# A change to a kernel

A Trainium2 kernel in raw Bass. Each change is traced through the code before it is run; then its result is given, and at the end why.

## The inputs

From the reference program:

~~~python
kernel_name = 'mk_decoder_postln_d2_seqx_r4_8726a9'
~~~

The reference program's inputs, by name, type and shape:

~~~text
x: float32 [4, 512, 256]
ctx_768: float32 [4, 64, 192]
mask_BxS2_bk0: bool [4, 64]
mask_BxS_bf1: bool [4, 512]
mask_BxS2_bf1: bool [4, 64]
L0_attn_W_qkv: float32 [256, 768]
L0_attn_b_qkv: float32 [768]
L0_attn_W_out: float32 [256, 256]
L0_attn_b_out: float32 [256]
L0_xattn_ln_x_g: float32 [192]
L0_xattn_ln_x_b: float32 [192]
L0_xattn_ln_l_g: float32 [256]
L0_xattn_ln_l_b: float32 [256]
L0_xattn_qn_g: float32 [64]
L0_xattn_kn_g: float32 [64]
L0_xattn_Wq: float32 [256, 256]
L0_xattn_Wkv: float32 [512, 192]
L0_xattn_Wlkv: float32 [512, 256]
L0_xattn_Wo: float32 [256, 256]
L0_xattn_bo: float32 [256]
L0_ffn_Wr: float32 [256, 8]
L0_ffn_W1: float32 [8, 256, 1024]
L0_ffn_W2: float32 [8, 1024, 256]
L1_attn_Wq: float32 [256, 1024]
L1_attn_Wk: float32 [256, 1024]
L1_attn_Wv: float32 [256, 1024]
L1_attn_pre_proj: float32 [16, 16]
L1_attn_post_proj: float32 [16, 16]
L1_attn_mem_k: float32 [16, 16, 64]
L1_attn_mem_v: float32 [16, 16, 64]
L1_attn_Wo: float32 [1024, 256]
L1_attn_bo: float32 [256]
L1_xattn_Wq: float32 [256, 128]
L1_xattn_Wk: float32 [192, 128]
L1_xattn_Wv: float32 [192, 256]
L1_xattn_W_film_in: float32 [256, 512]
L1_xattn_b_film_in: float32 [512]
L1_xattn_W_film_out: float32 [256, 512]
L1_xattn_b_film_out: float32 [512]
L1_xattn_g_norm_in: float32 [256]
L1_xattn_b_norm_in: float32 [256]
L1_xattn_g_norm_out: float32 [256]
L1_xattn_b_norm_out: float32 [256]
L1_xattn_g_ffn: float32 [256]
L1_xattn_b_ffn: float32 [256]
L1_xattn_W1: float32 [256, 1024]
L1_xattn_b1: float32 [1024]
L1_xattn_W2: float32 [1024, 256]
L1_xattn_b2: float32 [256]
L1_xattn_log_dt: float32 [256]
L1_xattn_A_re: float32 [256, 64]
L1_xattn_A_im: float32 [256, 64]
L1_xattn_C_re: float32 [256, 64]
L1_xattn_C_im: float32 [256, 64]
L1_xattn_D_skip: float32 [256]
L1_xattn_mod_gate: float32 []
L1_ffn_router_w: float32 [256, 64]
L1_ffn_router_b: float32 [64]
L1_ffn_w1: float32 [64, 256, 64]
L1_ffn_b1: float32 [64, 64]
L1_ffn_w2: float32 [64, 64, 256]
L1_ffn_b2: float32 [64, 256]
L1_ffn_sw1: float32 [2, 256, 512]
L1_ffn_sb1: float32 [2, 512]
L1_ffn_sw2: float32 [2, 512, 256]
L1_ffn_sb2: float32 [2, 256]
~~~

## The kernel

This version passes the check below. Parts that the changes do not touch are left out, as marked.

~~~python
from contextlib import ExitStack
import numpy as np
import concourse.bass as bass
from concourse import mybir
F32 = mybir.dt.float32
I32 = mybir.dt.int32
U8 = mybir.dt.uint8
ACT = mybir.ActivationFunctionType
ALU = mybir.AluOpType
AX = mybir.AxisListType
P = 128
B, S, D = 4, 512, 256
# ... lines 13 to 18 stand in the diff
        self.nc, self.dram = nc, dram
# ... lines 20 to 32 stand in the diff
    def ps(name, shape):
        return ctx.enter_context(nc.psum_tensor(f"{tag}_{name}", shape, F32))
    def sem(name):
        return ctx.enter_context(nc.semaphore(f"{tag}_{name}"))
    return sb, ps, sem
def turn_semaphores(nc, ctx, tag):
    taken = []
    def sem(name):
        taken.append(ctx.enter_context(nc.semaphore(f"{tag}_{name}")))
        return taken[-1]
# ... lines 43 to 47 left out
def recycle(nc):
    free = sorted(nc.released_uncleared_semaphores)
# ... lines 50 to 56 left out
def load_inputs(nc, G):
    with ExitStack() as ctx:
        sb, ps, sem = buffers(nc, ctx, "ld")
        loaded = sem("loaded")
        with nc.Block() as block:
            @block.sync
            def _(sp):
                sp.dma_start(G.ident[:], G.dram["c_ident"]).then_inc(loaded, 16)
                for b in range(B):
                    sp.dma_start(G.x[:, b * NT:(b + 1) * NT, :],
                                 G.dram["x"][b].rearrange("(t p) d -> p t d", p=P)).then_inc(loaded, 16)
                sp.wait_ge(loaded, 16 * (B + 1))
def chain(eng, sem):
    count = [0]
    def step(ins):
        count[0] += 1
        ins.then_inc(sem, 1)
        eng.wait_ge(sem, count[0])
    return step
def norm_stage(nc, G, tag, add=True, norm=True, turn=True, store=None, src=None, dst=None, gain=None):
    src = G.x if src is None else src
    dst = G.x if dst is None else dst
    with ExitStack() as ctx:
        sb, ps, sem = buffers(nc, ctx, tag)
        stats = sb("stats", [P, TT, 6])
        mv = G.mv
        std = sb("std", [P, TT])
        rstd = sb("rstd", [P, TT])
        gb = sb("gb", [P, 2, KD])
        pT = [ps(f"pT{i}", [P, NT, P]) for i in range(2)]
        moments_ready, std_ready, x_ready = sem("moments_ready"), sem("std_ready"), sem("x_ready")
        turned, copied, dve_steps, stored = sem("turned"), sem("copied"), sem("dve_steps"), sem("stored")
        loaded = sem("loaded")
# ... lines 90 to 93 left out
                def _(sp):
                    with nc.allow_non_contiguous_dma(reason="a gain's features onto partitions"):
                        for i, v in enumerate(gain):
                            sp.dma_start(gb[:, i, :], v.rearrange("(k p) -> p k", p=P)).then_inc(loaded, 16)
# ... lines 98 to 151 left out
                def _(sp):
                    for b in range(B):
                        sp.wait_ge(x_ready, sums + (b + 1) * NT)
                        sp.dma_start(store[b].rearrange("(t p) d -> p t d", p=P),
                                     dst[:, b * NT:(b + 1) * NT, :]).then_inc(stored, 16)
                    sp.wait_ge(stored, 16 * B)
# ... lines 158 to 161 left out
        sb, ps, sem = buffers(nc, ctx, "a0")
# ... lines 163 to 166 left out
        ones = sb("ones", [1, P])
# ... lines 168 to 178 left out
        py = [ps(f"py{i}", [P, D]) for i in range(2)]
        loaded = sem("loaded")
# ... lines 181 to 183 left out
        turned, cT_ready, y_full, y_done, dve_steps = sem("turned"), sem("cT_ready"), sem("y_full"), sem("y_done"), sem("dve_steps")
        one = sem("one")
# ... lines 186 to 188 left out
            def _(sp):
                sp.dma_start(w[:], d["L0_attn_W_qkv"].rearrange("(k p) n -> p k n", p=P)).then_inc(loaded, 16)
                sp.dma_start(bias[:], d["L0_attn_b_qkv"].rearrange("(a n) -> a n", a=1)).then_inc(loaded, 16)
                sp.dma_start(wo[:], d["L0_attn_W_out"].rearrange("(k p) n -> p k n", p=P)).then_inc(loaded, 16)
                sp.dma_start(bo[:], d["L0_attn_b_out"].rearrange("(a n) -> a n", a=1)).then_inc(loaded, 16)
# ... lines 194 to 206 left out
                def turn(i):
                    pe.wait_ge(cx_ready, i + 1)
                    if i >= 2:
                        pe.wait_ge(cT_ready, i - 1)
                    for k in range(KD):
                        ins = pe.transpose(pc[i % 2][:, k, :], cx[:, i % 2, k * P:(k + 1) * P], G.ident[:])
                    ins.then_inc(turned, 1)
# ... lines 214 to 333 left out
C, DC = 64, 192
PC = DC // 2
def context_stage(nc, G):
    with ExitStack() as ctx:
        sb, ps, sem = buffers(nc, ctx, "cx")
        raw = sb("raw", [C, B, DC])
        nrm = sb("nrm", [C, B, DC])
        stats = sb("stats", [C, B, 6])
        mv = sb("mv", [C, B, 2])
        std = sb("std", [C, B])
        gb = sb("gb", [PC, 2, 2])
        pT = [ps(f"pT{i}", [PC, 2, B, C]) for i in range(2)]
        loaded, moments, rooted, normed, turned, dve_steps = (
            sem("loaded"), sem("moments"), sem("rooted"), sem("normed"), sem("turned"), sem("dve_steps"))
# ... lines 348 to 350 left out
            def _(sp):
                sp.dma_start(raw[:], d["ctx_768"].rearrange("b c d -> c b d")).then_inc(loaded, 16)
                with nc.allow_non_contiguous_dma(reason="a gain's features onto partitions"):
                    sp.dma_start(gb[:, 0, :], d["L0_xattn_ln_x_g"].rearrange("(k p) -> p k", p=PC)).then_inc(loaded, 16)
                    sp.dma_start(gb[:, 1, :], d["L0_xattn_ln_x_b"].rearrange("(k p) -> p k", p=PC)).then_inc(loaded, 16)
# ... lines 356 to 373 left out
            def _(act):
                act.wait_ge(moments, 1)
                act.activation(std[:], std[:], ACT.Sqrt).then_inc(rooted, 1)
                act.wait_ge(turned, 1)
                act.copy(G.ctxT[:], pT[0][:].rearrange("p k b c -> p k (b c)"))
                act.wait_ge(turned, 2)
                for k in range(2):
                    act.activation(G.ctxnT[:, k, :], pT[1][:, k].rearrange("p b c -> p (b c)"), ACT.Identity,
                                   bias=gb[:, 1, k:k + 1], scale=gb[:, 0, k:k + 1])
            @block.tensor
            def _(pe):
                pe.wait_ge(loaded, 48)
                for i, src in enumerate((raw, nrm)):
                    if i == 1:
                        pe.wait_ge(normed, 1)
                    for k in range(2):
                        for b in range(B):
                            ins = pe.transpose(pT[i][:, k, b, :], src[:, b, k * PC:(k + 1) * PC], G.ident[0:C, 0:C])
                    ins.then_inc(turned, 1)
# ... lines 393 to 397 left out
        sbo, _, _ = buffers(nc, outer, "x0o")
# ... lines 399 to 406 left out
        sb, ps, sem = buffers(nc, ctx, "xp")
# ... lines 408 to 417 left out
        pT = [ps(f"pT{i}", [P, 4, P]) for i in range(3)]
        loaded, gained = sem("loaded"), sem("gained")
        qk_full, v_full, squared, summed = sem("qk_full"), sem("v_full"), sem("squared"), sem("summed")
        rooted, scaled, turned, stored, v_stored, dve_steps = (
            sem("rooted"), sem("scaled"), sem("turned"), sem("stored"), sem("v_stored"), sem("dve_steps"))
        d = G.dram
        N = TT + B
# ... lines 425 to 466 left out
                def turn(i):
                    n, h0 = part(i)
                    pe.wait_ge(scaled, i + 1)
                    if i >= 3:
                        pe.wait_ge(stored, i - 2)
                    for c in range(h0 // 2, 4):
                        ins = pe.transpose(pT[i % 3][:, c, 0:n],
                                           qk[0:n, i % 2, 2 * c:2 * c + 2, :].rearrange("p h c -> p (h c)"),
                                           G.ident[0:n, 0:n])
                    ins.then_inc(turned, 1)
# ... lines 477 to 494 left out
                def root(i):
                    n, h0 = part(i)
                    act.wait_ge(summed, i + 1)
                    if i >= 2:
                        act.wait_ge(scaled, i - 1)
                    act.activation(rms[0:n, i % 2, h0:], ss[0:n, i % 2, h0:], ACT.Sqrt, scale=1.0 / DX
                                   ).then_inc(rooted, 1)
# ... lines 502 to 552 left out
def cross_attend(nc, G, qT, kT, v, vc):
    with ExitStack() as ctx:
        sb, ps, sem = buffers(nc, ctx, "xa")
# ... lines 556 to 559 left out
        pick = sb("pick", [P, P])
# ... lines 561 to 567 left out
        pT = [ps(f"pT{i}", [P, NT, P]) for i in range(2)]
        misc = ps("misc", [P, 512])
        pC, py = misc[0:C, 0:2 * P].rearrange("p (a q) -> p a q", a=2), misc[:, D:2 * D]
        pO = ps("pO", [P, S])
        loaded, hidden, scored, maxed, exped = sem("loaded"), sem("hidden"), sem("scored"), sem("maxed"), sem("exped")
        normed, turned, pcopied, o_full, o_read = (
            sem("normed"), sem("turned"), sem("pcopied"), sem("o_full"), sem("o_read"))
        y_full, y_done, dve_steps = sem("y_full"), sem("y_done"), sem("dve_steps")
        d = G.dram
        PAIRS = B * HX2
        STEPS = PAIRS * NT
# ... lines 579 to 585 left out
        with nc.Block() as block:
            @block.sync
            def _(sp):
                sp.dma_start(wo[:], d["L0_xattn_WoT"].rearrange("(k p) n -> p k n", p=P)).then_inc(loaded, 16)
                sp.dma_start(bo[:], d["L0_xattn_bo"].partition_broadcast(P)).then_inc(loaded, 16)
                sp.dma_start(mask[:], d["mask_BxS2_bk0"].rearrange("b c -> (b c)").partition_broadcast(P)
                             ).then_inc(loaded, 16)
                sp.dma_start(pick[:], d["c_pick"]).then_inc(loaded, 16)
# ... lines 594 to 663 left out
            def _(act):
                def exps(s):
                    for a in range(2):
# ... lines 667 to 669 left out
                        act.activation(probs[:, s % 2, a, :], sc[a][:, 0:KEYS], ACT.Exp, bias=negmax[:, s % 2, a:a + 1],
                                       scale=1.0, accum_out=den[:, s % 2, a:a + 1]).then_inc(exped, 1)
                def copies(s):
                    p, t = s // NT, s % NT
                    if t == 0 and p >= 2:
                        act.wait_ge(o_full, p - 1)
                    cols = slice(t * P, (t + 1) * P)
                    for a in range(2):
                        act.wait_ge(turned, 3 * s + a + 1)
                        act.copy(pT_sb[:, p % 2, a, :, cols], pT[a][:]).then_inc(pcopied, 1)
                    act.wait_ge(turned, 3 * s + 3)
                    act.copy(pC_sb[:, p % 2, :, cols], pC).then_inc(pcopied, 1)
# ... lines 682 to 695 left out
            def _(dve):
# ... lines 697 to 700 left out
                dve.tensor_scalar(hide[:], hide[:], 1.0, 1e30, ALU.subtract, ALU.mult).then_inc(hidden, 1)
# ... lines 702 to 714 left out
                for s in range(-1, STEPS + 2 * NT):
                    if 0 <= s < STEPS:
                        normalise(s)
                    if out_of(s):
                        b, t = out_of(s)
                        dve.wait_ge(y_full, b * NT + t + 1)
                        dve.tensor_tensor(G.branch[:, b * NT + t, :], py, bo[:], ALU.add).then_inc(y_done, 1)
# ... lines 722 to 725 left out
        G.ctxnT = ctx.enter_context(nc.sbuf_tensor("ctxnT", [PC, 2, B * C], F32))
        context_stage(nc, G)
        l0_cross_body(nc, G)
def l0_cross_body(nc, G):
    norm_stage(nc, G, "nl", add=False, dst=G.branch,
               gain=(G.dram["L0_xattn_ln_l_g"], G.dram["L0_xattn_ln_l_b"]))
    l0_cross_attention(nc, G)
# ... lines 733 to 739 stand in the diff
            def _(pool):
                pool.memset(blank[:], 0.0).then_inc(blanked, 1)
# ... lines 742 to 749 stand in the diff
            def _(sp):
                sp.wait_ge(cleared, 16)
NS = 64
LO, HI = 32, 16
MAGIC = 1.5 * 2 ** 23
TWO_PI = 6.283185
CHUNKS = 8
CW = D // CHUNKS
class ConvolutionKernel:
    def __init__(self, nc, G, ctx):
        sb, ps, sem = buffers(nc, ctx, "sk")
        self.nc, self.G = nc, G
# ... lines 762 to 767 left out
        self.whole = sb("whole", [P, CW, LO + 2 * HI])
        self.grow = sb("grow", [P, CW, LO + HI])
        self.V = sb("V", [P, D, LO])
        self.U = G.branch[:].rearrange("p t d -> p (t d)").rearrange("p (d n) -> p d n", n=HI)
        angle, whole, grow = (x[:].rearrange("p c n -> p (c n)") for x in (self.angle, self.whole, self.grow))
# ... lines 773 to 775 left out
        self.loaded, self.dve_steps = sem("loaded"), sem("dve_steps")
        self.exp_in, self.exp_out = sem("exp_in"), sem("exp_out")
        self.sin_in, self.sin_out = sem("sin_in"), sem("sin_out")
        self.steps = [0]
    def load(self, sp):
        d = self.G.dram
        for n, to in self.par.items():
# ... lines 783 to 790 left out
    def step(self, dve, ins):
        self.steps[0] += 1
        ins.then_inc(self.dve_steps, 1)
        dve.wait_ge(self.dve_steps, self.steps[0])
# ... lines 795 to 808 left out
        def step(ins):
            self.step(dve, ins)
# ... lines 811 to 856 left out
    def column(self, x, n, c):
        return x[:, c * CW:(c + 1) * CW].unsqueeze(2).to_broadcast([P, CW, n])
    def row(self, x, n):
# ... lines 860 to 865 stand in the diff
            dve.tensor_tensor(grow[:, :, 0:LO], self.column(self.ar, LO, c), self.row(self.low, LO), mult)
            dve.tensor_tensor(grow[:, :, LO:LO + HI], self.column(self.ar, HI, c), self.row(self.high, HI), mult
                              ).then_inc(self.exp_in, 1)
            dve.tensor_tensor(angle[:, :, self.LOW], self.column(self.tau, LO, c), self.row(self.low, LO), mult)
# ... lines 870 to 876 left out
        elif k == 2:
            self.step(dve, dve.tensor_scalar(whole[:], angle[:], MAGIC, MAGIC, ALU.add, ALU.subtract))
            dve.tensor_tensor(angle[:], angle[:], whole[:], ALU.subtract).then_inc(self.sin_in, 1)
# ... lines 880 to 893 left out
    def waves(self, act, c):
        act.wait_ge(self.sin_in, c + 2)
        act.activation(self.angle[:], self.angle[:], ACT.Sin, scale=TWO_PI).then_inc(self.sin_out, 1)
E0, F0 = 8, 1024
TOP0 = 2
class RoutedTokens:
    def __init__(self, sb, w1_loaded):
        self.gates = sb("gates", [P, TOP0, TT])
        self.slot = sb("slot", [P, TOP0, TT], I32)
        self.expert = sb("expert", [1, SLOTS], I32)
        self.w1 = sb("w1", [P, E0, KD, F0])
        self.w1_loaded = w1_loaded
def l0_route(nc, G, R, K):
# ... lines 907 to 912 stand in the diff
        place = sb("place", [1, SLOTS])
        lg = sb("lg", [P, TT, E0])
# ... lines 915 to 917 left out
        eq = sb("eq", [P, TT, E0, E0])
        chosen = sb("chosen", [P, TT, E0])
        PAD = TT // 2
        run = [sb(f"run{i}", [P, PAD + TT, E0]) for i in range(2)]
# ... lines 922 to 925 left out
        slot = sb("slot", [P, TOP0, TT])
# ... lines 927 to 931 left out
        loaded, full, shifted, exped, dve_steps = sem("loaded"), sem("full"), sem("shifted"), sem("exped"), sem("dve_steps")
        padded, counted, ranked = sem("padded"), sem("counted"), sem("ranked")
        d = G.dram
# ... lines 935 to 940 stand in the diff
                sp.dma_start(place[:], d["c_place"].rearrange("(a n) -> a n", a=1)).then_inc(loaded, 16)
                K.load(sp)
                for e_ in range(E0):
                    sp.dma_start(R.w1[:, e_], d["L0_ffn_W1"][e_].rearrange("(k p) f -> p k f", p=P)
                                 ).then_inc(R.w1_loaded, 16)
            @block.gpsimd
            def _(pool):
                pool.memset(ones[:], 1.0).then_inc(padded, 1)
                for x in run:
                    pool.memset(x[:, 0:PAD, :], 0.0).then_inc(padded, 1)
                for x in tiles:
# ... lines 952 to 958 stand in the diff
                                        start=(k == 0), stop=(k == KD - 1))
# ... lines 960 to 966 left out
                pe.matmul(out, ones[:], runs[:, (PAD - 1) * E0:(PAD + TT - 1) * E0], start=False, stop=True
                          ).then_inc(counted, 1)
            @block.scalar
# ... lines 970 to 981 stand in the diff
                                  ).then_inc(shifted, 1)
                dve.wait_ge(shifted, 1)
                this, other = lg[:].unsqueeze(3).to_broadcast(four), lg[:].unsqueeze(2).to_broadcast(four)
# ... lines 985 to 1024 left out
                step(dve.tensor_scalar(expert[:], expert[:], float(E0 - 1), None, ALU.min))
                dve.tensor_copy(R.expert[:], expert[:])
                for n in range(TOP0):
# ... lines 1028 to 1034 stand in the diff
    with ExitStack() as outer:
# ... lines 1036 to 1062 stand in the diff
        FT = F0 // P
        HF = FT // 2
        w2 = sb("w2", [P, 2, FT, D])
        xs = sb("xs", [P, 3, D])
        xsT = sb("xsT", [P, 2, KD, P])
        ys = sb("ys", [P, 3, D])
        flat = G.xT[:].rearrange("p k n -> p (k n)")
        h = [flat[:, i * F0:(i + 1) * F0] for i in range(2)]
        hT = [flat[:, (2 + i) * F0:(3 + i) * F0].rearrange("p (f q) -> p f q", f=FT) for i in range(2)]
        px = ps("px", [P, KD, P])
# ... lines 1073 to 1081 stand in the diff
            @block.sync
            def _(sp):
# ... lines 1084 to 1102 stand in the diff
                    if j + 3 < SLOTS:
# ... lines 1104 to 1112 stand in the diff
                def turn_rows(j):
                    pe.wait_ge(xs_loaded[j % 3], 16 * (j // 3 + 1))
                    if j >= 1:
                        pe.wait_ge(x_ready, j)
# ... lines 1117 to 1119 left out
                def hidden(j):
                    e = pe.value_load(R.expert[0:1, j:j + 1], min_val=0, max_val=E0 - 1)
                    pe.wait_ge(x_ready, j + 1)
# ... lines 1123 to 1138 left out
                def out(j):
                    pe.wait_ge(w2_loaded[j % 2], 16 * (j // 2 + 1))
                    if j >= 2:
                        pe.wait_ge(y_done, j - 1)
                    for f in range(FT):
                        if f % HF == 0:
                            pe.wait_ge(hT_ready, 2 * j + f // HF + 1)
# ... lines 1146 to 1151 stand in the diff
                for j in range(SLOTS):
                    turn_hidden(j)
# ... lines 1154 to 1159 stand in the diff
            def _(act):
                def rows(j):
                    act.wait_ge(x_turned, j + 1)
                    if j >= 2:
                        act.wait_ge(h_full, 2 * (j - 1))
                    act.copy(xsT[:, j % 2], px[:]).then_inc(x_ready, 1)
# ... lines 1166 to 1170 left out
                        act.activation(h[j % 2][:, half * 512:half * 512 + 512], ph[half][:], ACT.Relu).then_inc(h_done, 1)
                def result(j):
# ... lines 1173 to 1179 stand in the diff
                for j in range(SLOTS):
                    if j + 1 < SLOTS:
# ... lines 1182 to 1191 left out
            def _(dve):
                for j in range(SLOTS):
                    if j >= 2:
                        dve.wait_ge(y_full, j - 1)
# ... lines 1196 to 1201 stand in the diff
INNER1 = H1 * DH1
MEM = 16
# ... lines 1204 to 1267 left out
        sb, ps, sem = buffers(nc, ctx, "a1")
# ... lines 1269 to 1271 left out
        ones = sb("ones", [1, P])
        bo = sb("bo", [1, D])
        cut = sb("cut", [P, R8])
# ... lines 1275 to 1283 left out
        stage = sb("stage", [P, 2, 2 * KEYS1])
        rows = sb("rows", [P, 4, KEYS1])
# ... lines 1286 to 1299 left out
        loaded, mk_loaded, w_loaded, wk_loaded = sem("loaded"), sem("mk_loaded"), sem("w_loaded"), sem("wk_loaded")
# ... lines 1301 to 1307 left out
        dve_steps, found, compared, masked, inverted = (
            sem("dve_steps"), sem("found"), sem("compared"), sem("masked"), sem("inverted"))
        d = G.dram
        scale = DH1 ** -0.5
# ... lines 1312 to 1351 left out
                def keep(u):
                    _, n, j = u
                    b, i = l1_group(n)
                    wd = MEM + (i + 1) * P
                    x = first_unit[u]
                    sp.wait_ge(sc_read, fills_to(u))
                    sp.dma_start(G.l1_scores[b][i].rearrange("q (j a) w -> j q (a w)", a=2)[j],
                                 stage[:, x % 2, 0:2 * wd]).then_inc(stage_out[x % 2], 16)
# ... lines 1360 to 1771 left out
HV, DV = 4, 32
TOPV = 32
FR = 512
FT = FR // P
UNITS = TT // 2
def l1_modulated(nc, G):
    with ExitStack() as ctx:
        sb, ps, sem = buffers(nc, ctx, "lm")
# ... lines 1780 to 1784 left out
        keep = sb("keep", [P, TT])
        hide = sb("hide", [1, B, HV, C])
        ones = sb("ones", [1, P])
# ... lines 1788 to 1798 left out
        root = sb("root", [P, TT])
# ... lines 1800 to 1802 left out
        gate = sb("gate", [P, 1])
        skip = sb("skip", [P, D])
        dft = sb("dft", [P, NT, 2 * FR])
# ... lines 1806 to 1815 left out
        pf = [ps(f"pf{i}", [P, 512]) for i in range(2)]
# ... lines 1817 to 1819 left out
        hidden, spread_ready, rooted, again_ready = (
            sem("hidden"), sem("spread_ready"), sem("rooted"), sem("again_ready"))
        cleared, lone, bias_row = sem("cleared"), sem("lone"), sem("bias_row")
# ... lines 1823 to 1827 left out
        skipped, o_full, o_read, dve_steps = sem("skipped"), sem("o_full"), sem("o_read"), sem("dve_steps")
        d = G.dram
        scale = DV ** -0.5
# ... lines 1831 to 1840 left out
        with nc.Block() as block:
# ... lines 1842 to 2101 left out
            def _(dve):
# ... lines 2103 to 2107 left out
                def step(ins):
                    dve.wait_ge(dve_steps, mark(ins))
# ... lines 2110 to 2177 left out
                dve.tensor_scalar(again[:], again[:], EPS, None, ALU.add).then_inc(spread_ready, 1)
                dve.memset(ones[:], 1.0).then_inc(hidden, 1)
                dve.wait_ge(rooted, 1)
                dve.reciprocal(again[:], root[:]).then_inc(again_ready, 1)
# ... lines 2182 to 2209 left out
                for m in range(FT):
                    product(B - 1, m)
                for j in range(NT):
# ... lines 2213 to 2283 stand in the diff
def constants():
    query = np.arange(P)[:, None] // H1
    key = np.arange(R8)[None, :]
    turns = (np.arange(S)[:, None] * (2 * np.arange(FR)[None, :] + 1) % (4 * FR)) / (4 * FR)
    dft = np.concatenate([np.cos(2 * np.pi * turns), -np.sin(2 * np.pi * turns)], 1)
    real = (np.arange(P) < NS)[:, None]
    phase = np.where(real, 0.25, 0.0).astype(np.float32)
# ... lines 2291 to 2297 stand in the diff
            "c_inv": (dft.T / FR).astype(np.float32).copy(),
            "c_cut8": np.where(key > query, HIDE, 0).astype(np.float32)}
PAIRS, SHARED = E1 // 2, ES * FS // P
ITEMS = SHARED + PAIRS
FK = 4 * D // P
def l1_tail(nc, G, store):
    with ExitStack() as ctx:
        sb, ps, sem = buffers(nc, ctx, "tl")
# ... lines 2306 to 2311 left out
        stats = sb("stats", [P, TT, 6])
        mv = sb("mv", [P, TT, 2])
        std = sb("std", [P, TT])
        rstd = sb("rstd", [P, TT])
# ... lines 2316 to 2331 left out
        gate = sb("gate", [P, 4, S])
# ... lines 2333 to 2335 left out
        py = [ps(f"py{i}", [P, S]) for i in range(NT)]
        pT = [ps(f"pT{i}", [P, S]) for i in range(2)]
        mlp_in, expert_in, w2_in = sem("mlp_in"), sem("expert_in"), [sem(f"w2_in{i}") for i in range(2)]
        gain_in, small_in = sem("gain_in"), sem("small_in")
        moments, rooted, h_ready, x_ready = sem("moments"), sem("rooted"), sem("h_ready"), sem("x_ready")
        t_full, act_read, dve_read = sem("t_full"), sem("act_read"), sem("dve_read")
        h_full, h_done, y_full, y_read = sem("h_full"), sem("h_done"), sem("y_full"), sem("y_read")
        biased, shifted, exped, weighed = sem("biased"), sem("shifted"), sem("exped"), sem("weighed")
        cw_ready, kept, gate_in, ready, used = (
            sem("cw_ready"), sem("kept"), [sem(f"gate_in{i}") for i in range(4)], sem("ready"), sem("used"))
        ones, dve_steps, stored = sem("ones"), sem("dve_steps"), sem("stored")
# ... lines 2347 to 2365 left out
        with nc.Block() as block:
# ... lines 2367 to 2395 left out
                def keep(b):
                    sp.wait_ge(cw_ready, b + 1)
                    sp.dma_start(G.l1_gates[b], cw[0:E1, b * S:(b + 1) * S]).then_inc(kept, 16)
# ... lines 2399 to 2421 left out
            def _(pool):
                pool.memset(cw[E1:, :], 1.0).then_inc(ones, 1)
                pool.wait_ge(ones, 1)
                pool.wait_ge(small_in, 16 * 9)
                for b in range(B):
                    pool.wait_ge(h_ready, NT * (b + 1))
                    x = G.branch[:, tiles(b), :]
                    pool.tensor_tensor(x, x, bm2[:].unsqueeze(1).to_broadcast([P, NT, D]), ALU.add).then_inc(biased, 1)
# ... lines 2430 to 2553 left out
                def root(kind, b):
                    at = ROOTS.index((kind, b))
                    r = slice(NT, TT) if (kind, b) == ("nf", 1) else tiles(b)
                    act.wait_ge(moments, at + 1)
                    act.activation(std[:, r], rstd[:, r], ACT.Sqrt).then_inc(rooted, 1)
# ... lines 2559 to 2629 left out
            def _(dve):
# ... lines 2631 to 2701 left out
                def weighted(x):
# ... lines 2703 to 2707 left out
                    dve.tensor_tensor(hT[:, r % 3, :], act_out[:, x % 3, :], gate[:, r % 4, :], ALU.mult).then_inc(ready, 1)
# ... lines 2709 to 2742 left out
                normal_x("out", B - 1)
def build(nc, dram, out):
# ... lines 2745 to 2752 stand in the diff
        load_inputs(nc, G)
        norm_stage(nc, G, "n0", add=False, norm=False)
# ... lines 2755 to 2761 stand in the diff
def kernel(**inputs):
    import concourse.bacc as bacc
    from concourse.bass_utils import run_bass_kernel_spmd
    nc = bacc.Bacc("TRN2", target_bir_lowering=False, num_devices=1)
    arrays, dram = {}, {}
# ... lines 2767 to 2776 left out
    for name, a in (given | constants()).items():
        a = a.reshape(1) if a.ndim == 0 else a
        arrays[f"in_{name}"] = a
        dram[name] = nc.dram_tensor(f"in_{name}", a.shape, U8 if a.dtype == np.bool_ else mybir.dt.from_np(a.dtype), kind="ExternalInput").ap()
# ... lines 2781 to 2784 left out
~~~

## The check

Each version is built for the chip and then run in the instruction-level simulator with its race detector on. The run must end, and the outputs must be finite and agree with the reference within bounds. A version can fail by a data race, a semaphore race, a deadlock, NaN or inf, wrong values, a read of memory that it has not written, or a refusal by the build. The simulator fills memory that was never written with NaN and refuses most reads of bytes that still belong to an earlier tile.

## Change 1, to the kernel above

~~~diff
--- before.py
+++ after.py
@@ -13,6 +13,7 @@
 NT = S // P
 TT = B * NT
 KD = D // P
+ROW = D + 2
 EPS = 1e-5
 class Shared:
     def __init__(self, nc, ctx, dram):
@@ -20,13 +21,15 @@
         def sb(name, shape):
             return ctx.enter_context(nc.sbuf_tensor(name, shape, F32))
         self.x = sb("x", [P, TT, D])
-        self.branch = sb("branch", [P, TT, D])
+        room = sb("branch", [P, TT * ROW])
+        self.branch = room[:, 0:TT * D].rearrange("p (t d) -> p t d", t=TT)
+        self.packed = room[:].rearrange("p (t w) -> p t w", t=TT)
         self.xT = sb("xT", [P, KD, B * S])
         self.ident = sb("ident", [P, P])
         self.mv = sb("mv", [P, TT, 2])
         self.ctxT = ctx.enter_context(nc.sbuf_tensor("ctxT", [PC, 2, B * C], F32))
-        self.scattered = ctx.enter_context(nc.semaphore("scattered"))
-        self.fetched = [ctx.enter_context(nc.semaphore(f"fetched{b}")) for b in range(B)]
+        self.scattered = [ctx.enter_context(nc.semaphore(f"scattered{i}")) for i in range(B + 1)]
+        self.returned = [ctx.enter_context(nc.semaphore(f"returned{i}")) for i in range(3)]
 def buffers(nc, ctx, tag):
     def sb(name, shape, dt=F32):
         return ctx.enter_context(nc.sbuf_tensor(f"{tag}_{name}", shape, dt))
@@ -733,7 +736,7 @@
 def cleared_attention(nc, G):
     with ExitStack() as ctx:
         sb, ps, sem = buffers(nc, ctx, "z0")
-        blank = sb("blank", [P, D])
+        blank = sb("blank", [P, ROW])
         blanked, cleared = sem("blanked"), sem("cleared")
         with nc.Block() as block:
             @block.gpsimd
@@ -742,8 +745,11 @@
             @block.sync
             def _(sp):
                 sp.wait_ge(blanked, 1)
+                with nc.allow_non_contiguous_dma(reason="one number for each partition"):
+                    sp.dma_start(blank[:, D:D + 1], G.dram["c_rows"][:, TT:TT + 1]).then_inc(blanked, 16)
+                sp.wait_ge(blanked, 17)
                 sp.dma_start(G.sorted_x.rearrange("(j p) d -> p j d", p=P),
-                             blank[:].unsqueeze(1).to_broadcast([P, SLOTS, D])).then_inc(cleared, 16)
+                             blank[:].unsqueeze(1).to_broadcast([P, SLOTS, ROW])).then_inc(cleared, 16)
         l0_attention(nc, G)
         with nc.Block() as block:
             @block.sync
@@ -860,6 +866,7 @@
         return x[:].unsqueeze(1).to_broadcast([P, CW, n])
     LOW, COS, SIN = slice(0, LO), slice(LO, LO + HI), slice(LO + HI, LO + 2 * HI)
     PIECES = 4
+    STEPS = 7
     def piece(self, dve, c, k):
         angle, whole, grow, mult = self.angle, self.whole, self.grow, ALU.mult
         if k == 0:
@@ -907,6 +914,7 @@
     with ExitStack() as ctx:
         sb, ps, sem = buffers(nc, ctx, "r0")
         wr = sb("wr", [P, KD, E0])
+        rows = sb("rows", [P, TT])
         below = sb("below", [P, E0, E0])
         before = sb("before", [P, P])
         ones = sb("ones", [P, P])
@@ -935,6 +943,7 @@
         with nc.Block() as block:
             @block.sync
             def _(sp):
+                sp.dma_start(rows[:], d["c_rows"][:, 0:TT]).then_inc(loaded, 16)
                 sp.dma_start(wr[:], d["L0_ffn_Wr"].rearrange("(k p) n -> p k n", p=P)).then_inc(loaded, 16)
                 sp.dma_start(below[:], d["c_below"].partition_broadcast(P)).then_inc(loaded, 16)
                 sp.dma_start(before[:], d["c_before"]).then_inc(loaded, 16)
@@ -952,7 +961,7 @@
                     pool.memset(x[:, 0:E0 // 2], 0.0).then_inc(padded, 1)
             @block.tensor
             def _(pe):
-                pe.wait_ge(loaded, 64)
+                pe.wait_ge(loaded, 80)
                 for t in range(TT):
                     for k in range(KD):
                         ins = pe.matmul(pl[:, t, :], G.xT[:, k, t * P:(t + 1) * P], wr[:, k, :],
@@ -970,12 +979,14 @@
             def _(act):
                 act.wait_ge(shifted, 1)
                 act.activation(e[:], lg[:], ACT.Exp).then_inc(exped, 1)
+                for t in range(TT):
+                    act.copy(G.packed[:, t, 0:D], G.x[:, t, :])
             @block.vector
             def _(dve):
                 step = chain(dve, dve_steps)
                 four = [P, TT, E0, E0]
                 all_ = [P, TT, E0]
-                dve.wait_ge(loaded, 64)
+                dve.wait_ge(loaded, 80)
                 dve.wait_ge(full, 1)
                 step(dve.reduce_max(top[:], pl[:], AX.X))
                 dve.tensor_tensor(lg[:], pl[:], top[:].unsqueeze(2).to_broadcast(all_), ALU.subtract
@@ -1028,7 +1039,10 @@
                     ins = dve.tensor_tensor(eq[:, :, n, :], eq[:, :, n, :], e[:], ALU.mult)
                 step(ins)
                 for n in range(TOP0):
-                    dve.reduce_sum(R.gates[:, n, :], eq[:, :, n, :], AX.X)
+                    ins = dve.reduce_sum(R.gates[:, n, :], eq[:, :, n, :], AX.X)
+                step(ins)
+                dve.tensor_copy(G.packed[:, :, D], rows[:])
+                dve.tensor_copy(G.packed[:, :, D + 1], R.gates[:, 0, :])
 SLOTS = TOP0 * TT + E0 - 1
 FAR = 65536.0
 def l0_ffn(nc, G):
@@ -1036,27 +1050,36 @@
         sb = buffers(nc, outer, "f0o")[0]
         R = RoutedTokens(sb, outer.enter_context(nc.semaphore("f0o_w1_loaded")))
         K = ConvolutionKernel(nc, G, outer)
+        K.taps = sb("taps", [P, NT, D])
         l0_route(nc, G, R, K)
         l0_sort(nc, G, R, K)
         l0_experts(nc, G, R, K)
-        l0_combine(nc, G, R, K)
+        l0_combine_and_norm(nc, G, R, K)
 def l0_sort(nc, G, R, K):
     with ExitStack() as ctx:
         sb, ps, sem = buffers(nc, ctx, "s0")
+        second = sem("second")
         with nc.Block() as block:
             @block.gpsimd
             def _(pool):
-                for t in range(TT):
-                    for n in range(TOP0):
+                for n in range(TOP0):
+                    for t in range(TT):
+                        if n:
+                            pool.wait_ge(second, t // NT + 1)
                         pool.indirect_dma_start(G.sorted_x, bass.IndirectOffsetOnAxis(ap=R.slot[:, n, t:t + 1], axis=0),
-                                                G.x[:, t, :], None).then_inc(G.scattered, 16)
-                pool.wait_ge(G.scattered, 16 * TOP0 * TT)
+                                                G.packed[:, t, :], None).then_inc(G.scattered[t // NT if n == 0 else B], 16)
+                pool.wait_ge(G.scattered[B], 16 * TT)
             @block.scalar
             def _(act):
                 K.coefficients_act(act)
             @block.vector
             def _(dve):
                 K.coefficients_dve(dve)
+                for b in range(B):
+                    r = slice(b * NT, (b + 1) * NT)
+                    dve.wait_ge(G.scattered[b], 16 * NT)
+                    dve.tensor_scalar(G.packed[:, r, D], G.packed[:, r, D], float(TT * P), None, ALU.add)
+                    dve.tensor_copy(G.packed[:, r, D + 1], R.gates[:, 1, r]).then_inc(second, 1)
 def l0_experts(nc, G, R, K):
     with ExitStack() as ctx:
         sb, ps, sem = buffers(nc, ctx, "f0")
@@ -1073,9 +1096,15 @@
         ph = [ps(f"ph{i}", [P, 512]) for i in range(2)]
         pT = [ps(f"pT{i}", [P, HF, P]) for i in range(2)]
         py = [ps(f"py{i}", [P, D]) for i in range(2)]
+        pk = ps("pk", [LO, CW, HI])
+        tapped, taps_read = sem("tapped"), sem("taps_read")
+        made = K.steps[0]
         xs_loaded = [sem(f"xs_loaded{i}") for i in range(3)]
         w2_loaded = [sem(f"w2_loaded{i}") for i in range(2)]
-        y_stored = [sem(f"y_stored{i}") for i in range(3)]
+        meta = sb("meta", [P, SLOTS, 2])
+        place = sb("place", [P, SLOTS], I32)
+        meta_in, placed = sem("meta_in"), sem("placed")
+        y_stored = G.returned
         x_turned, x_ready, h_full, h_done = sem("x_turned"), sem("x_ready"), sem("h_full"), sem("h_done")
         h_turned, hT_ready, y_full, y_done = sem("h_turned"), sem("hT_ready"), sem("y_full"), sem("y_done")
         with nc.Block() as block:
@@ -1084,19 +1113,18 @@
                 def rows(j):
                     if j >= 3:
                         sp.wait_ge(x_turned, j - 2)
-                    sp.dma_start(xs[:, j % 3, :], G.sorted_x[j * P:(j + 1) * P, :]).then_inc(xs_loaded[j % 3], 16)
+                    sp.dma_start(xs[:, j % 3, :], G.sorted_x[j * P:(j + 1) * P, 0:D]).then_inc(xs_loaded[j % 3], 16)
                 def second(j):
                     if j >= 2:
                         sp.wait_ge(y_full, j - 1)
                     e = sp.value_load(R.expert[0:1, j:j + 1], min_val=0, max_val=E0 - 1)
                     sp.dma_start(w2[:, j % 2], G.dram["L0_ffn_W2"][bass.ds(e, 1)].rearrange("a (k p) f -> p (a k) f", p=P)
                                  ).then_inc(w2_loaded[j % 2], 16)
-                def store(j):
-                    sp.wait_ge(y_done, j + 1)
-                    sp.dma_start(G.sorted_y[j * P:(j + 1) * P, :], ys[:, j % 3, :]).then_inc(y_stored[j % 3], 16)
                 rows(0)
                 rows(1)
                 second(0)
+                with nc.allow_non_contiguous_dma(reason="place and gate of each sorted row"):
+                    sp.dma_start(meta[:], G.sorted_x.rearrange("(j p) w -> p j w", p=P)[:, :, D:ROW]).then_inc(meta_in, 16)
                 rows(2)
                 second(1)
                 for j in range(SLOTS):
@@ -1104,9 +1132,15 @@
                         rows(j + 3)
                     if j + 2 < SLOTS:
                         second(j + 2)
-                    store(j)
+            @block.gpsimd
+            def _(pool):
+                pool.wait_ge(placed, 1)
+                for j in range(SLOTS):
+                    pool.wait_ge(y_done, j + 1)
+                    pool.indirect_dma_start(G.token_y, bass.IndirectOffsetOnAxis(ap=place[:, j:j + 1], axis=0),
+                                            ys[:, j % 3, :], None).then_inc(y_stored[j % 3], 16)
                 for i in range(3):
-                    sp.wait_ge(y_stored[i], 16 * len(range(i, SLOTS, 3)))
+                    pool.wait_ge(y_stored[i], 16 * len(range(i, SLOTS, 3)))
             @block.tensor
             def _(pe):
                 pe.wait_ge(R.w1_loaded, 16 * E0)
@@ -1146,6 +1180,13 @@
                         ins = pe.matmul(py[j % 2][:], hT[j % 2][:, f, :], w2[:, j % 2, f, :],
                                         start=(f == 0), stop=(f == FT - 1))
                     ins.then_inc(y_full, 1)
+                def taps(c):
+                    pe.wait_ge(K.dve_steps, made + K.STEPS * (c + 1))
+                    if c >= 1:
+                        pe.wait_ge(taps_read, c)
+                    for i in range(CW):
+                        ins = pe.matmul(pk[:, i, :], K.V[:, CW * c + i, :], K.U[:, CW * c + i, :], start=True, stop=True)
+                    ins.then_inc(tapped, 1)
                 turn_rows(0)
                 turn_rows(1)
                 hidden(0)
@@ -1154,6 +1195,8 @@
                     if j + 1 < SLOTS:
                         hidden(j + 1)
                     out(j)
+                    if j % K.PIECES == 1 and 1 <= j // K.PIECES <= CHUNKS:
+                        taps(j // K.PIECES - 1)
                     if j + 2 < SLOTS:
                         turn_rows(j + 2)
             @block.scalar
@@ -1173,7 +1216,9 @@
                     act.wait_ge(y_full, j + 1)
                     if j >= 3:
                         act.wait_ge(y_stored[j % 3], 16 * (j // 3))
-                    act.copy(ys[:, j % 3, :], py[j % 2][:]).then_inc(y_done, 1)
+                    if j == 0:
+                        act.wait_ge(meta_in, 16)
+                    act.activation(ys[:, j % 3, :], py[j % 2][:], ACT.Identity, scale=meta[:, j, 1:2]).then_inc(y_done, 1)
                 rows(0)
                 rows(1)
                 relu(0)
@@ -1196,6 +1241,16 @@
                     for half in range(2):
                         dve.wait_ge(h_turned, 2 * j + half + 1)
                         dve.tensor_copy(hT[j % 2][:, half * HF:half * HF + HF, :], pT[half][:]).then_inc(hT_ready, 1)
+                    if j == 0:
+                        dve.wait_ge(meta_in, 16)
+                        dve.tensor_copy(place[:], meta[:, :, 0]).then_inc(placed, 1)
+                    c = j // K.PIECES - 1
+                    if j % K.PIECES == 2 and 0 <= c < CHUNKS:
+                        dve.wait_ge(tapped, c + 1)
+                        for a in range(4):
+                            ins = dve.tensor_copy(K.taps[32 * a:32 * a + 32, :, CW * c:CW * c + CW],
+                                                  pk[:, :, :].rearrange("l c (j a) -> l a j c", a=4)[:, a])
+                        ins.then_inc(taps_read, 1)
                     if j // K.PIECES < CHUNKS:
                         K.piece(dve, j // K.PIECES, j % K.PIECES)
 H1, DH1 = 16, 64
@@ -2213,71 +2268,109 @@
                     result(B - 1, j)
 E1, F1, TOPE = 64, 64, 8
 ES, FS = 2, 512
-def l0_combine(nc, G, R, K):
+def l0_combine_and_norm(nc, G, R, K):
     with ExitStack() as ctx:
-        sb, ps, sem = buffers(nc, ctx, "sp")
-        kl = sb("kl", [P, NT, D])
-        pk = [ps(f"pk{i}", [LO, 32, HI]) for i in range(2)]
+        sb, ps, sem = buffers(nc, ctx, "cn")
+        stats = sb("stats", [P, TT, 6])
+        mv = sb("mv", [P, TT, 2])
+        std = sb("std", [P, TT])
+        rstd = sb("rstd", [P, TT])
         pf = [ps(f"pf{i}", [P, 512]) for i in range(2)]
-        summed, copied, stored, weighed = sem("summed"), sem("copied"), sem("stored"), sem("weighed")
-        dft_in, spectrum, kept = sem("dft_in"), sem("spectrum"), sem("kept")
-        N = D // 32
+        pT = [ps(f"pT{i}", [P, NT, P]) for i in range(2)]
+        dft_in, spectrum, kept, stored = sem("dft_in"), sem("spectrum"), sem("kept"), sem("stored")
+        moments, rooted, x_ready = sem("moments"), sem("rooted"), sem("x_ready")
+        turned, copied, dve_steps = sem("turned"), sem("copied"), sem("dve_steps")
+        fetched = [sem(f"fetched{b}") for b in range(B)]
         room = R.w1[:].rearrange("p e k f -> p (e k f)")
         Y, T = TOP0 * TT * D, NT * 2 * FR
         y = room[:, 0:Y].rearrange("p (n t d) -> p n t d", n=TOP0, t=TT)
         dft = room[:, Y:Y + T].rearrange("p (k f) -> p k f", k=NT)
         kf = room[:, Y + T:Y + T + 2 * FT * D].rearrange("p (n d) -> p n d", d=D)
         with nc.Block() as block:
-            @block.gpsimd
-            def _(pool):
-                for t in range(TT):
-                    for n in range(TOP0):
-                        pool.indirect_dma_start(y[:, n, t, :], None, G.sorted_y,
-                                                bass.IndirectOffsetOnAxis(ap=R.slot[:, n, t:t + 1], axis=0)
-                                                ).then_inc(G.fetched[t // NT], 16)
             @block.tensor
             def _(pe):
-                for n in range(N):
-                    if n >= 2:
-                        pe.wait_ge(copied, n - 1)
-                    for i in range(32):
-                        ins = pe.matmul(pk[n % 2][:, i, :], K.V[:, 32 * n + i, :], K.U[:, 32 * n + i, :],
-                                        start=True, stop=True)
-                    ins.then_inc(summed, 1)
-                pe.wait_ge(dft_in, 16)
-                pe.wait_ge(copied, N)
-                for m in range(2 * FT):
+                def transform(m):
                     if m >= 2:
                         pe.wait_ge(kept, m - 1)
                     for k in range(NT):
-                        ins = pe.matmul(pf[m % 2][:, 0:D], dft[:, k, m * P:(m + 1) * P], kl[:, k, :],
+                        ins = pe.matmul(pf[m % 2][:, 0:D], dft[:, k, m * P:(m + 1) * P], K.taps[:, k, :],
                                         start=(k == 0), stop=(k == NT - 1))
                     ins.then_inc(spectrum, 1)
+                def turn(b):
+                    pe.wait_ge(x_ready, NT * (b + 1))
+                    for k in range(KD):
+                        n = b * KD + k
+                        if n >= 2:
+                            pe.wait_ge(copied, n - 1)
+                        for q in range(NT):
+                            ins = pe.transpose(pT[n % 2][:, q, :], G.x[:, b * NT + q, k * P:(k + 1) * P], G.ident[:])
+                        ins.then_inc(turned, 1)
+                pe.wait_ge(dft_in, 16)
+                for m in range(FT):
+                    transform(m)
+                turn(0)
+                for m in range(FT, 2 * FT):
+                    transform(m)
+                for b in range(1, B):
+                    turn(b)
             @block.scalar
             def _(act):
-                for m in range(2 * FT):
+                def keep(m):
                     act.wait_ge(spectrum, m + 1)
                     act.copy(kf[:, m, :], pf[m % 2][:, 0:D]).then_inc(kept, 1)
+                def root(b):
+                    r = slice(b * NT, (b + 1) * NT)
+                    act.wait_ge(moments, b + 1)
+                    act.activation(std[:, r], rstd[:, r], ACT.Sqrt).then_inc(rooted, 1)
+                def copies(b):
+                    for k in range(KD):
+                        n = b * KD + k
+                        act.wait_ge(turned, n + 1)
+                        act.copy(G.xT[:, k, b * S:(b + 1) * S], pT[n % 2][:].rearrange("p a b -> p (a b)")
+                                 ).then_inc(copied, 1)
+                for m in range(FT):
+                    keep(m)
+                root(0)
+                copies(0)
+                for m in range(FT, 2 * FT):
+                    keep(m)
+                for b in range(1, B):
+                    root(b)
+                    copies(b)
             @block.vector
             def _(dve):
-                for n in range(N):
-                    dve.wait_ge(summed, n + 1)
-                    for a in range(4):
-                        ins = dve.tensor_copy(kl[32 * a:32 * a + 32, :, 32 * n:32 * n + 32],
-                                              pk[n % 2][:, :, :].rearrange("l c (j a) -> l a j c", a=4)[:, a])
-                    ins.then_inc(copied, 1)
-                for t in range(TT):
-                    if t % NT == 0:
-                        dve.wait_ge(G.fetched[t // NT], 16 * TOP0 * NT)
-                    dve.tensor_scalar(G.branch[:, t, :], y[:, 0, t, :], R.gates[:, 0, t:t + 1], None, ALU.mult
-                                      ).then_inc(weighed, 1)
-                for t in range(TT):
-                    dve.wait_ge(weighed, t + 1)
-                    dve.scalar_tensor_tensor(G.branch[:, t, :], y[:, 1, t, :], R.gates[:, 1, t:t + 1],
-                                             G.branch[:, t, :], ALU.mult, ALU.add)
+                step = chain(dve, dve_steps)
+                for b in range(B):
+                    r = range(b * NT, (b + 1) * NT)
+                    rr = slice(b * NT, (b + 1) * NT)
+                    for n in range(TOP0):
+                        dve.wait_ge(fetched[b], 16 * (n + 1))
+                        step(dve.tensor_tensor(G.x[:, rr, :], G.x[:, rr, :], y[:, n, rr, :], ALU.add))
+                    for t in r:
+                        ins = dve.bn_stats(stats[:, t, :], G.x[:, t, :])
+                    step(ins)
+                    for t in r:
+                        ins = dve.bn_aggr(mv[:, t, :], stats[:, t, :])
+                    step(ins)
+                    dve.tensor_scalar(rstd[:, rr], mv[:, rr, 1], EPS, None, ALU.add).then_inc(moments, 1)
+                    dve.wait_ge(rooted, b + 1)
+                    step(dve.reciprocal(rstd[:, rr], std[:, rr]))
+                    for t in r:
+                        dve.tensor_scalar(G.x[:, t, :], G.x[:, t, :], mv[:, t, 0:1], rstd[:, t:t + 1],
+                                          ALU.subtract, ALU.mult).then_inc(x_ready, 1)
             @block.sync
             def _(sp):
+                def rows(b, n):
+                    t = (n * B + b) * NT
+                    sp.dma_start(y[:, n, b * NT:(b + 1) * NT, :],
+                                 G.token_y[t * P:(t + NT) * P, :].rearrange("(t p) d -> p t d", p=P)
+                                 ).then_inc(fetched[b], 16)
+                for n in range(TOP0):
+                    rows(0, n)
                 sp.dma_start(dft, G.dram["c_dft"].rearrange("(k p) f -> p k f", p=P)).then_inc(dft_in, 16)
+                for b in range(1, B):
+                    for n in range(TOP0):
+                        rows(b, n)
                 sp.wait_ge(kept, 2 * FT)
                 sp.dma_start(G.s4d_spectrum, kf.rearrange("p n d -> p (n d)")).then_inc(stored, 16)
                 sp.wait_ge(stored, 16)
@@ -2291,7 +2384,8 @@
     half = np.where(real, [[2.0, 0.0, 0.0, -2.0]], [[0.0, -2.0, -2.0, 0.0]]).astype(np.float32)
     pick = np.zeros((P, P), np.float32)
     pick[[0, P // 2]] = 1.0
-    return {"c_pick": pick, "c_before": np.triu(np.ones((P, P), np.float32), 1), "c_place": np.arange(SLOTS, dtype=np.float32),
+    rows = (np.arange(TT + 1)[None, :] + (np.arange(TT + 1) == TT) * (TOP0 - 1) * TT) * P + np.arange(P)[:, None]
+    return {"c_rows": rows.astype(np.float32), "c_pick": pick, "c_before": np.triu(np.ones((P, P), np.float32), 1), "c_place": np.arange(SLOTS, dtype=np.float32),
             "c_ident": np.eye(P, dtype=np.float32), "c_below": np.tril(np.ones((E0, E0), np.float32), -1),
             "c_phase": phase, "c_half": half, "c_low": np.arange(LO, dtype=np.float32),
             "c_high": LO * np.arange(HI, dtype=np.float32), "c_dft": dft.astype(np.float32),
@@ -2745,8 +2839,8 @@
     with ExitStack() as ctx:
         G = Shared(nc, ctx, dram)
         G.s4d_spectrum = nc.dram_tensor("s4d_spectrum", (P, 2 * FT * D), F32).ap()
-        G.sorted_x = nc.dram_tensor("sorted_x", (SLOTS * P, D), F32).ap()
-        G.sorted_y = nc.dram_tensor("sorted_y", (SLOTS * P, D), F32).ap()
+        G.sorted_x = nc.dram_tensor("sorted_x", (SLOTS * P, ROW), F32).ap()
+        G.token_y = nc.dram_tensor("token_y", ((TOP0 * TT + 1) * P, D), F32).ap()
         G.l1_gates = nc.dram_tensor("l1_gates", (B, E1, S), F32).ap()
         G.l1_scores = [[nc.dram_tensor(f"l1_scores{b}{i}", (P, H1, MEM + (i + 1) * P), F32).ap() for i in range(NT)]
                        for b in range(B)]
@@ -2755,7 +2849,8 @@
         for i, stage in enumerate((cleared_attention, l0_cross, l0_ffn, l1_attention)):
             stage(nc, G)
             recycle(nc)
-            norm_stage(nc, G, f"n{i + 1}", add=stage is not l1_attention)
+            if stage is not l0_ffn:
+                norm_stage(nc, G, f"n{i + 1}", add=stage is not l1_attention)
         l1_modulated(nc, G)
         recycle(nc)
         l1_tail(nc, G, out)
~~~

### Trace

1. The hunks, in diff order.
- `ROW = 258`. `Shared`: `branch` becomes a view of `room` [P, 4128]. `packed` is a [P, 16, 258] view of the same bytes. There are five `scattered` and three `returned` semaphores.
- `cleared_attention`: `blank` widens, a DMA fills column D, and `blanked` goes to 17.
- `ConvolutionKernel`: `STEPS = 7`.
- `l0_route`: `rows` is loaded, `loaded` waits become 80, ACT and DVE fill `packed`.
- `l0_ffn`: `K.taps` is added and the combine is renamed.
- `l0_sort`: two waves of scatters of `packed`, with semaphore `second`.
- `l0_experts`: `pk`, `meta`, `place`, taps on PE and DVE, a scatter into `token_y`, gate scaling on ACT.
- `l0_combine_and_norm`: loads of `token_y`, spectrum, addition, norm, transposes.
- `constants`: `c_rows`. `build`: new DRAM shapes, and the norm is skipped after `l0_ffn`.

2. Clearing. The memset brings `blanked` to 1, `wait_ge(blanked, 1)` precedes the DMA, and the DMA adds 16. `wait_ge(blanked, 17)` needs both. Nothing else adds, so neither wait can be met early. The semaphore is not dedicated to DMA and is not 0 at the DMA's first use, against the Trainium skill's DMA rules for kernel authors. No printed line shows a build check for it, so it remains a small risk. Values: `c_rows[:, 16]` = (16 + 16)·128 + p = 4096 + p, gate 0.

3. Routing. The loads on `loaded` are rows, wr, below, before, place: five, 80, the full total. ACT writes columns 0:256 of each packed row, DVE writes columns 256 and 257: disjoint bytes. The last `reduce_sum` is stepped before `G.packed[:, :, D + 1]` reads `R.gates`, and `rows` is covered by the wait for 80. The old branch was added to x in norm n2 before this stage, so overwriting it is harmless.

4. Sorting. In wave n = 0, tiles 0..3 raise `scattered[0]` to 64. DVE waits for 64, all four of that group, before it changes columns D and D+1. `second` then reaches 1 and wave n = 1 reads tiles 0..3. The last group needs `second` = 4. `scattered[4]` ends at 256, matching `16 * TT`. Places become t·128 + p + 2048 for n = 1. Does `coefficients_dve` write `K.U`, which lies over `packed`? Its lines are left out, so that is not decided here.

5. Expert metadata. `meta` reads [P, 39, 2] from `sorted_x` after the sort block. ACT waits `meta_in` at j = 0, before the first scale operand, and its own order covers later j. DVE waits too, converts to int32 and raises `placed`, for which Pool waits. The scale is a [P, 1] fp32 operand, legal on ScalarE.

6. Return scatter. Pool waits `y_done >= j+1`. ACT reuses `ys[j % 3]` only after `y_stored[j % 3] >= 16*(j//3)`: at j = 3 that is 16, with one DMA in flight on that semaphore. At the end each gets 13·16 = 208, and all three are awaited. Real rows have distinct places. Padding rows all go to 4096 + p. Could scatters j and j+1 be in flight with the same padding row? Yes: tail tiles of pure padding can be adjacent, and only distance three is ordered. The data are zeros both times (zero input, zero gate) and are never read. It is an unordered DRAM overlap nonetheless. Whether the detector resolves indirect row addresses is not shown.

7. Taps. DVE handles pieces of chunk c at j = 4c..4c+3. PE runs `taps(0)` at j = 5, `taps(7)` at j = 33. DVE copies chunk 0 at j = 6 and chunk 7 at j = 34; SLOTS is 39. PE at j = 5 needs steps from DVE's j = 3, and DVE at j = 6 needs `tapped` from PE's j = 5: no cycle. `taps_read >= c` protects `pk`. The number of steps in a chunk, and whether the U and V writes are stepped, depend on left-out lines.

8. PSUM. Banks: px 1, ph 2, pT 2, py 2, pk 1, which is 8. `pk` is [32, 32, 16], exactly 2 KiB. It fits. The combine uses four banks.

9. SBUF. `K.taps` adds 4 KiB per partition during route, sort and experts, and meta and place under 0.5 KiB. The total cannot be formed from the printed lines.

10. Combine space. Y = 8192, T = 4096, kf = 2048, sum 14336, below the 16384 of `R.w1`. Its last expert read is a block earlier. The `token_y` writes were awaited by Pool.

11. Combine semaphores. `rows(b, n)` does `.then_inc(fetched[b], 16)` for both n. SP issues `rows(0, 0)` and `rows(0, 1)` back to back without a wait, so both are in flight on `fetched[0]`. DVE for n = 0 does `dve.wait_ge(fetched[b], 16 * (n + 1))`, that is 16, then reads `y[:, 0, rr, :]`. Can other increments supply the 16? The total is 32. Each DMA has 128 partitions outermost, so 16 engines each add 1. A count of 16 can consist of, say, 12 from the first and 4 from the second.

12. Does issue order on SP close this? The Trainium skill's DMA page states that two DMAs in flight sharing one semaphore let such a wait pass early, with stale partitions observed, and asks for one semaphore per in-flight slot. No line separates the two loads. For b = 1, 2, 3 the same pair is issued together. For n = 1 the wait is 32, the full total, and sound. The n = 0 wait is the fault. The other partial waits printed (`xs_loaded[j % 3]`, `w2_loaded[j % 2]`, `y_stored[j % 3]`) split their semaphores so that one DMA is in flight on each.

13. Rest of the combine. The adds and statistics are stepped. `rstd` is written, `moments` incremented, ACT roots into `std`, DVE waits `rooted` b+1. PE waits `x_ready` 4(b+1) before `turn(b)`, and `copied >= n-1` protects pT. PE order is transform 0..3, turn(0), transform 4..7, turn(1..3). ACT's order matches. Besides its own steps and `fetched[b]`, DVE depends only on `rooted`, which ACT first gives after keep(3). No cycle. `G.xT` is written by ACT alone.

14. Weighing. Numerics and counts appear right. The wait for 16 on `fetched[b]` with two DMAs in flight is certain on every schedule as an ambiguous wait. The padding overlap in `token_y` comes earlier in the program, but is only visible to a detector that follows indirect addresses, and it is harmless in value. The forecast is a semaphore race at `fetched[b]`; the residual chance is that the simulator treats DMAs of one queue as ordered.

Verdict before the run: it fails with a semaphore race (chance of passing: 27 in 100).

### Result

The version failed with a data race.

~~~text
RaceCondition: Single-core race (core 0)
WRITE(token_y) without proper synchronization with prior op WRITE(token_y) that updates returned2 to 192, but this WRITE only waited on returned2 >= 176. Both are SDMA packets (numbered per (queue, engine) ring, over the whole run, in the order their producers registered them): prior is packet #67 on SWDGE queue 0 (qPoolDynamic) engine 6; current is packet #68 on SWDGE queue 0 (qPoolDynamic) engine 6: same ring (engine 6), but no packet from #67 up to (not including) #68 carries DMB or WB, and a bit on the later packet itself orders nothing before it. Remedy: DMB or WB on the earlier packet (o [cut]
Prior Instruction I-5427 :  PL DMACopy out=[dt.float32@token_y_set:[[256, 4224], [1, 256]]] in=[dt.float32@f0_ys_set+512:[[768, 128], [1, 256]], dt.int32@f0_place_set+35:[[39, 128], [1, 1]], R[Pool_last_index_5425]] queue=qPoolDynamic mode=Copy oob_is_err=True cce_op=AluOpType.bypass single_packet=False ant_dge_precooked=False  update:S[returned2]+=16
Current Instruction I-5431 :  PL DMACopy out=[dt.float32@token_y_set:[[256, 4224], [1, 256]]] in=[dt.float32@f0_ys_set:[[768, 128], [1, 256]], dt.int32@f0_place_set+36:[[39, 128], [1, 1]], R[Pool_last_index_5429]] queue=qPoolDynamic mode=Copy oob_is_err=True cce_op=AluOpType.bypass single_packet=False ant_dge_precooked=False  update:S[returned0]+=16
~~~

## Trying a fix

Step 6 found it. I-5427 is slot 35 (`returned2` to 192) and I-5431 slot 36; the wait for 176 covers slot 32 only. Both write padding rows 4096 + p. Pool must await scatter j - 1. Step 12's ambiguous `fetched[b]` wait is mended too.

~~~diff
--- before.py
+++ after.py
@@ -1138,4 +1138,6 @@
                 for j in range(SLOTS):
                     pool.wait_ge(y_done, j + 1)
+                    if j >= 1:
+                        pool.wait_ge(y_stored[(j - 1) % 3], 16 * ((j - 1) // 3 + 1))
                     pool.indirect_dma_start(G.token_y, bass.IndirectOffsetOnAxis(ap=place[:, j:j + 1], axis=0),
                                             ys[:, j % 3, :], None).then_inc(y_stored[j % 3], 16)
@@ -2345,5 +2347,5 @@
                     rr = slice(b * NT, (b + 1) * NT)
                     for n in range(TOP0):
-                        dve.wait_ge(fetched[b], 16 * (n + 1))
+                        dve.wait_ge(fetched[b], 16 * TOP0)
                         step(dve.tensor_tensor(G.x[:, rr, :], G.x[:, rr, :], y[:, n, rr, :], ALU.add))
                     for t in r:
~~~

Slot 36 now waits for `returned2` at 192, and every scatter follows the one before it, so no two writes of a padding row overlap. The next increment of each awaited semaphore is issued after the wait, so no count is ambiguous and no cycle arises. `fetched[b]` is awaited at its total of 32. The combine has not yet been exercised, so a fault in its left-out surroundings or in values remains the main risk. Chance of passing: 84 in 100.

The patched version passed the check.

The run confirms that the patched version passes the simulator's check; it was not run on a chip. The patch closes the overlap but adds more order than needed: scatters with distinct rows now wait too, giving up their overlap. A separate set of 128 dump rows for each slot would do, so "must await" is too strong. "covers slot 32 only" is wrong: 176 counts slots 2 to 32 of `returned2`. The `fetched[b]` hunk, never tested alone, gives up adding choice 0 while choice 1 loads.

## Why change 1 failed

The Trainium skill's DMA page decides it: a shared ring does not order the writes of two DMAs, and a kernel author orders them by a wait for completion. Before the change each result went by a plain store to its own slot's rows of `sorted_y`, so padding shared no row.

A chip's result would not be harmed by this fault: gate 0 makes both writes zero, and `rows(b, n)` reads only rows below 4096.

The trace in hindsight. Step 6 found the overlap, but left open "Whether the detector resolves indirect row addresses is not shown". Step 14 then ranked it behind `fetched[b]`, though it stands earlier in the program.

Step 14's clause that the overlap "is only visible to a detector that follows indirect addresses" is false, and that doubt could not save the version. The message prints all of `token_y` as each scatter's output, so a detector that took that pattern as written, blind to row addresses, would object to an earlier pair of adjacent scatters. One that resolves them finds the shared rows. The passing kernel shows which: its scatters into `G.sorted_x` are issued without waits between them, to distinct rows, and pass. SLOTS = 39 against 32 tiles of real rows makes adjacent padding likely.

Steps 11 and 12 name a second real hazard, but the failing run stopped before it, so step 14's forecast of a semaphore race at `fetched[b]` as the failure was wrong. The patched version waits for the full total there, so no run shows whether the checker reports it.

To carry over. When scatters in flight together send unused rows to a dump area, check that the dump rows differ between scatters as well as within one; equal values that nobody reads do not excuse the overlap to a race detector.
